# A change to a kernel

A Trainium2 kernel in Tile for eight cores. Each change is traced through the code before it is run; then its result is given, and at the end why.

## The inputs

From the reference program:

~~~python
kernel_name = 'mk_sandwich_d1_jaxref_r4_15874d'
~~~

The reference program's inputs, by name, type and shape, before any split over the cores:

~~~text
L0_attn_x: bfloat16 [4, 512, 1024]
L0_attn_w_qkv: bfloat16 [1536, 1024]
L0_attn_b_qkv: bfloat16 [1536]
L0_attn_w_o: bfloat16 [1024, 1024]
L0_attn_b_o: bfloat16 [1024]
L0_ffn_gate_w: bfloat16 [8, 1024]
L0_ffn_base_w: bfloat16 [1024, 1024]
L0_ffn_base_b: bfloat16 [1024]
L0_ffn_lora_A: bfloat16 [8, 16, 1024]
L0_ffn_lora_B: bfloat16 [8, 1024, 16]
~~~

## The kernel

This version passes the check below.

~~~python
import math
from contextlib import ExitStack
import ml_dtypes
import numpy as np
import concourse.bass as bass
import concourse.tile as tile
from concourse import mybir
from concourse.kernels.custom_comms.operand import DstId, remote_transfer
from concourse.libnrt import (
    PhysicalAddress,
    get_dma_mask_from_physical,
    logical_to_physical_core_id,
)
BF = mybir.dt.bfloat16
F32 = mybir.dt.float32
ACT = mybir.ActivationFunctionType
ALU = mybir.AluOpType
AX = mybir.AxisListType
GROUPS = [list(range(8))]
EPS = 1e-5
def input_shard_spec():
    return {
        "L0_attn_x": (("core_a", "core_b"), None, None),
        "L0_attn_w_o": (("core_a", "core_b", "hbm"), None),
        "L0_ffn_base_w": (("core_a", "core_b", "hbm"), None),
        "L0_ffn_lora_A": (("core_a", "core_b", "hbm"), None, None),
        "L0_ffn_lora_B": (None, ("core_a", "core_b", "hbm"), None),
    }
def _consts():
    p = np.arange(128)
    t = np.arange(512)
    inv = 1.0 / 10000.0 ** (np.arange(0, 32, 2, dtype=np.float32) / 32)
    ang = t[None, :].astype(np.float32) * inv[(p % 32) // 2][:, None]
    cos = np.cos(ang)
    sin = np.sin(ang) * np.where(p % 2 == 0, -1.0, 1.0)[:, None]
    perm = np.zeros((128, 128), np.float32)
    perm[p ^ 1, p] = 1.0
    ident = np.eye(128, dtype=np.float32)
    mask = np.zeros((128, 512), np.float32)
    mask[:, 384:] = np.where(p[None, :] > p[:, None], -1e30, 0.0)
    sel = np.zeros((128, 4, 128), np.float32)
    for j in range(4):
        sel[32 * j, j, :] = -1.0
    blk = (p[:, None] // 32 == np.arange(4)[None, :]).astype(np.float32)
    ones = np.ones((128, 128), np.float32)
    bc = np.zeros((128, 128), np.float32)
    bc[2:4, :] = 1.0
    parts = [ident, perm, ones, bc, cos, sin, blk, mask, sel.reshape(128, 512)]
    return np.concatenate(parts, 1).astype(ml_dtypes.bfloat16)
C_ID, C_PERM, C_ONE, C_BC, C_COS, C_SIN, C_BLK, C_END = np.cumsum(
    [0, 128, 128, 128, 128, 512, 512, 4]
).tolist()
SAFE = 63.0
def kernel(tc, ins, outs):
    nc = tc.nc
    out = outs[0]
    x = ins["L0_attn_x"]
    w_qkv, b_qkv = ins["L0_attn_w_qkv"], ins["L0_attn_b_qkv"]
    w_o, b_o = ins["L0_attn_w_o"], ins["L0_attn_b_o"]
    gate_w = ins["L0_ffn_gate_w"]
    base_w, base_b = ins["L0_ffn_base_w"], ins["L0_ffn_base_b"]
    lora_A, lora_B = ins["L0_ffn_lora_A"], ins["L0_ffn_lora_B"]
    scale = 1.0 / math.sqrt(32.0)
    of = out.rearrange("b s d -> (b s) d")
    ctab = nc.inline_tensor(_consts(), name="ctab")
    hs_sp = nc.sync.partition_id() % 2
    hs_pl = nc.gpsimd.partition_id() % 2
    with (
        tc.sbuf_pool(name="sb", bufs=1) as sb,
        tc.psum_pool(name="ps", bufs=2) as ps,
        nc.allow_low_precision("bf16 intermediates"),
        nc.allow_non_contiguous_dma("small weights"),
        ExitStack() as es,
        ExitStack() as early,
    ):
        ea = early.enter_context(tc.sbuf_pool(name="ea", bufs=1))
        wk = early.enter_context(tc.sbuf_pool(name="wk", bufs=2))
        nc.scalar.preload_act_table_set("natural_log_exp_and_others")
        xs = ea.tile([128, 4, 1024], BF, name="xs")
        ct = sb.tile([128, C_END], BF, name="ct")
        wq = ea.tile([128, 6, 1024], BF, name="wq")
        wor = ea.tile([128, 1024], BF, name="wor")
        wbs = ea.tile([128, 1024], BF, name="wbs")
        las = ea.tile([16, 1024], BF, name="las")
        lbs = ea.tile([128, 8, 16], BF, name="lbs")
        gws = ea.tile([8, 1024], BF, name="gws")
        w2 = ea.tile([2, 6, 128], BF, name="w2")
        bvb = ea.tile([128, 1], BF, name="bvb")
        brows = sb.tile([128, 2, 1024], BF, name="brows")
        xo = sb.tile([128, 2, 1024], BF, name="xo")
        def load_x(t, eng):
            eng.dma_start(out=xs[:, t, :], in_=x[0, t * 128 : (t + 1) * 128, :])
        def load_q(g):
            rows = w_qkv[bass.ds(hs_sp * 512, 512), :]
            nc.sync.dma_start(
                out=wq[:, g, :],
                in_=rows.rearrange("(j g d) i -> g j d i", j=4, g=4)[g],
            )
        epst = sb.tile([128, 1], F32, name="epst")
        warm = ea.tile([128, 512], BF, name="warm")
        nc.gpsimd.memset(warm[:], 1.0)
        nc.gpsimd.memset(epst[:], EPS)
        minus = sb.tile([128, 128], BF, name="minus")
        nc.gpsimd.memset(minus[:], -1.0)
        nc.scalar.dma_start(out=ct[:, 0:C_COS], in_=ctab[:, 0:C_COS])
        load_x(0, nc.sync)
        load_x(1, nc.scalar)
        def load_kv(i):
            nc.sync.dma_start(
                out=wq[:, 4 + i, :],
                in_=w_qkv[bass.ds(hs_sp * 128 + 1024 + 256 * i, 128), :],
            )
        load_kv(0)
        load_x(2, nc.sync)
        load_x(3, nc.scalar)
        load_q(0)
        nc.sync.dma_start(out=ct[:, C_COS:], in_=ctab[:, C_COS:C_END])
        load_kv(1)
        for g in range(1, 4):
            load_q(g)
        nc.sync.dma_start(out=wor[:], in_=w_o[:, :])
        nc.sync.dma_start(out=wbs[:], in_=base_w[:, :])
        nc.sync.dma_start(
            out=xo[:],
            in_=x[0, bass.ds(hs_sp * 256, 256), :].rearrange("(t p) d -> p t d", t=2),
        )
        nc.gpsimd.dma_start(
            out=w2[1:2, 0:4, :].rearrange("p g (j d) -> p g j d", j=4),
            in_=b_qkv[bass.ds(hs_pl * 512, 512)]
            .rearrange("(j g d) -> g j d", j=4, g=4)
            .unsqueeze(0),
        )
        nc.gpsimd.dma_start(
            out=w2[1:2, 4, :], in_=b_qkv[bass.ds(hs_pl * 128 + 1024, 128)].unsqueeze(0)
        )
        nc.gpsimd.dma_start(
            out=bvb[:], in_=b_qkv[bass.ds(hs_pl * 128 + 1280, 128)].unsqueeze(1)
        )
        nc.gpsimd.dma_start(out=las[:], in_=lora_A[0, :, :])
        nc.gpsimd.dma_start(out=gws[:], in_=gate_w[:, :])
        nc.gpsimd.dma_start(out=lbs[:], in_=lora_B[:, :, :].rearrange("e o r -> o e r"))
        for i, b in enumerate((b_o, base_b)):
            nc.gpsimd.dma_start(
                out=brows[:, i, :], in_=b[:].unsqueeze(0).to_broadcast([128, 1024])
            )
        ident = ct[:, C_ID : C_ID + 128]
        pack_o = ea.tile([128, 1024], BF, name="pack_o")
        pack_f = ea.tile([128, 1280], BF, name="pack_f")
        ag_o = sb.tile([128, 8, 1024], BF, name="ag_o")
        ag_f = sb.tile([128, 8, 1280], BF, name="ag_f")
        xa = sb.tile([128, 4, 256], BF, name="xa")
        groups = [range(a, b) for a, b in ((1, 2), (2, 3), (3, 4), (4, 6), (6, 8))]
        gath = [
            sb.tile([128, len(r), 1024], BF, name=f"gath{t}_{r[0]}")
            for t in range(2)
            for r in groups
        ]
        cc = es.enter_context(
            tc.collective(
                replica_groups=GROUPS,
                shared_outs=[ag_o[:], ag_f[:]]
                + [xa[:]]
                + [a[:] for a in gath],
                sems=13,
            )
        )
        s_ago, s_agf = cc.sems[0:2]
        s_xa, s_out = cc.sems[2], cc.sems[3:13]
        def mm(o, l, r, start=True, stop=True):
            nc.tensor.matmul(o, l, r, start=start, stop=stop, skip_group_check=True)
        def rsqrt(var, scl, name):
            rs = wk.tile([128, 2], F32, name="rs_" + name)
            nc.scalar.activation(
                out=rs[:, 0:1], in_=var, func=ACT.Ln, bias=epst[:], scale=scl
            )
            nc.scalar.activation(
                out=rs[:, 1:2], in_=rs[:, 0:1], func=ACT.Exp, scale=-0.5
            )
            return rs[:, 1:2]
        def ln_stats(halves, name):
            st = wk.tile([128, 2, 6], F32, name="st_" + name)
            for i, h in enumerate(halves):
                nc.vector.bn_stats(out=st[:, i, :], in_=h)
            mv = wk.tile([128, 2], F32, name="mv_" + name)
            nc.vector.bn_aggr(out=mv[:], in_=st[:].rearrange("p a b -> p (a b)"))
            return mv[:, 0:1], rsqrt(mv[:, 1:2], 1.0, name)
        kz = [ea.tile([128, 512], BF, name=f"kz{j}") for j in range(4)]
        wos = ea.tile([128, 2, 4, 128], BF, name="wos")
        iota = sb.tile([128, 8], F32, name="iota")
        xT = ea.tile([128, 8, 512], BF, name="xT")
        wqT = [ea.tile([128, 8, 128], BF, name=f"wqT{i}") for i in range(6)]
        vs = ea.tile([128, 4, 4, 33], BF, name="vs")
        bcol = sb.tile([128, 1], F32, name="bcol")
        qk = [ea.tile([128, 512], BF, name=f"qk{g}") for g in range(4)]
        sq = [ea.tile([128, 512], BF, name=f"sq{g}") for g in range(5)]
        cosr = ea.tile([128, 512], BF, name="cosr")
        sinr = ea.tile([128, 512], BF, name="sinr")
        mv4 = ea.tile([128, 4, 2], F32, name="mv4")
        rs4 = ea.tile([128, 4], F32, name="rs4")
        mc = ea.tile([128, 4, 4], BF, name="mc")
        msT = ea.tile([4, 512], BF, name="msT")
        kfull = ea.tile([128, 512], BF, name="kfull")
        def evac(eng, dst, src):
            if eng == "act":
                nc.scalar.copy(out=dst, in_=src)
            elif eng == "pool":
                nc.gpsimd.tensor_copy(out=dst, in_=src)
            else:
                nc.vector.tensor_copy(out=dst, in_=src)
        def turn(src, dst, eng, tag="t"):
            pt = ps.tile(
                [128, 8, 128], BF, name="pt", tag=tag, bufs=2 if tag == "t" else 1
            )
            for kt in range(8):
                nc.tensor.transpose(pt[:, kt, :], src(kt), ident)
            evac(eng, dst, pt[:])
        def turn_q(i, eng, tag="t"):
            turn(lambda kt: wq[:, i, kt * 128 : (kt + 1) * 128], wqT[i][:], eng, tag)
        def stats1(t):
            st = wk.tile([128, 2, 6], F32, name="st_ln1")
            for i in range(2):
                nc.vector.bn_stats(out=st[:, i, :], in_=xs[:, t, i * 512 : i * 512 + 512])
            nc.vector.bn_aggr(out=mv4[:, t, :], in_=st[:].rearrange("p a b -> p (a b)"))
        def columns():
            lv = wk.tile([128, 4], F32, name="lv")
            nc.scalar.activation(out=lv[:], in_=mv4[:, :, 1], func=ACT.Ln, bias=epst[:])
            nc.scalar.activation(out=rs4[:], in_=lv[:], func=ACT.Exp, scale=-0.5)
            nc.scalar.activation(out=mc[:, :, 1], in_=lv[:], func=ACT.Exp, scale=0.5)
            nc.vector.tensor_scalar(
                out=mc[:, :, 0], in0=mv4[:, :, 0], scalar1=-1.0, scalar2=None,
                op0=ALU.mult,
            )
            nc.vector.tensor_copy(out=mc[:, :, 2], in_=rs4[:])
            nc.vector.tensor_sub(out=mc[:, :, 3], in0=rs4[:], in1=mc[:, :, 2])
        def rows():
            pm = ps.tile([4, 512], BF, name="pm4", tag="t")
            for t in range(4):
                nc.tensor.transpose(pm[:, t * 128 : (t + 1) * 128], mc[:, t, :], ident)
            nc.vector.tensor_copy(out=msT[:], in_=pm[:])
            pr = ps.tile([128, 512], F32, name="prs", tag="t")
            mm(pr[:], ct[0:4, C_BC : C_BC + 128], msT[:])
            return pr
        def tables(pr):
            for dst, src in ((cosr, C_COS), (sinr, C_SIN)):
                nc.vector.tensor_mul(out=dst[:], in0=pr[:], in1=ct[:, src : src + 512])
        def row_sums(pw, i, g, first):
            for kt in range(8):
                mm(
                    pw[:, i, :], ct[:, C_ONE : C_ONE + 1], wqT[g][:, kt, :],
                    first and kt == 0, kt == 7,
                )
        def turn_x(t, eng, tag="t"):
            turn(
                lambda kt: xs[:, t, kt * 128 : (kt + 1) * 128],
                xT[:, :, t * 128 : (t + 1) * 128], eng, tag,
            )
        def proj_mm(pq, g, h, first):
            hs = slice(h * 256, (h + 1) * 256)
            for kt in range(8):
                mm(pq[:, hs], wqT[g][:, kt, :], xT[:, kt, hs], first and kt == 0, False)
        def proj_end(pq, g):
            mm(pq, w2[:, g, :], msT[0:2, :], False, True)
        def rope_in(pq, eng):
            qb = wk.tile([128, 512], BF, name="qb", bufs=3)
            evac(eng, qb[:], pq)
            return qb
        def rope_turn(qb):
            pr = ps.tile([128, 512], F32, name="pr", tag="t")
            mm(pr[:], ct[:, C_PERM : C_PERM + 128], qb[:])
            return pr
        def rope_cos(qb, eng):
            t1 = wk.tile([128, 512], BF, name="t1", bufs=3)
            eng.tensor_mul(out=t1[:], in0=qb[:], in1=cosr[:])
            return t1
        def rope_sin(pr):
            t2 = wk.tile([128, 512], BF, name="t2", bufs=3)
            nc.vector.tensor_mul(out=t2[:], in0=pr[:], in1=sinr[:])
            return t2
        def rope_sum(g, t1, t2):
            dst = qk[g] if g < 4 else kfull
            nc.vector.tensor_add(out=dst[:], in0=t1[:], in1=t2[:])
        def spread(js):
            for j in js:
                r = slice(32 * j, 32 * j + 32)
                nc.vector.tensor_copy(out=kz[j][r, :], in_=kfull[r, :])
        def square(g):
            src = qk[g] if g < 4 else kfull
            nc.gpsimd.tensor_mul(out=sq[g][:], in0=src[:], in1=src[:])
        wbc = ea.tile([128, 1024], BF, name="wbc")
        def centre():
            st = wk.tile([128, 2, 6], F32, name="st_b")
            for i in range(2):
                nc.vector.bn_stats(out=st[:, i, :], in_=wbs[:, i * 512 : (i + 1) * 512])
            mv = wk.tile([128, 2], F32, name="mv_b")
            nc.vector.bn_aggr(out=mv[:], in_=st[:].rearrange("p a b -> p (a b)"))
            nc.vector.tensor_scalar(
                out=wbc[:], in0=wbs[:], scalar1=mv[:, 0:1], scalar2=None,
                op0=ALU.subtract,
            )
        def big():
            return ps.tile([128, 2, 512], F32, name="pqb", tag="big")[:, 0, :]
        with tc.manual_schedule(
            engines={
                mybir.EngineType.PE, mybir.EngineType.Activation,
                mybir.EngineType.DVE, mybir.EngineType.Pool,
            }
        ):
            hs_pe = nc.tensor.partition_id() % 2
            def idle(n):
                wz = ps.tile([128, 512], F32, name="wz", tag="t")
                for i in range(n):
                    mm(wz[:], warm[:, 0:128], warm[:])
            idle(4)
            nc.gpsimd.memset(vs[:, :, :, 32], 1.0)
            nc.gpsimd.iota(
                iota[:], pattern=[[1, 8]], base=0, channel_multiplier=0,
                allow_small_or_imprecise_dtypes=True,
            )
            for j in range(4):
                nc.gpsimd.memset(kz[j][:], 0.0)
            for t in range(4):
                stats1(t)
            turn_x(0, "act")
            turn_x(1, "act")
            turn_q(4, "act", "o0")
            turn_x(2, "act")
            turn_x(3, "act", "o1")
            pqk, pq0 = big(), big()
            proj_mm(pqk, 4, 0, True)
            turn_q(0, "act")
            pwk = ps.tile([1, 2, 128], F32, name="pwk", tag="o0", bufs=1)
            row_sums(pwk, 0, 4, True)
            proj_mm(pqk, 4, 1, False)
            columns()
            nc.scalar.copy(out=w2[0:1, 4, :], in_=pwk[:, 0, :])
            prs = rows()
            proj_end(pqk, 4)
            tables(prs)
            qbk = rope_in(pqk, "act")
            pwq = ps.tile([1, 4, 128], F32, name="pwq", tag="o1", bufs=1)
            row_sums(pwq, 0, 0, True)
            nc.scalar.copy(out=w2[0:1, 0, :], in_=pwq[:, 0, :])
            proj_mm(pq0, 0, 0, True)
            t1k = rope_cos(qbk, nc.gpsimd)
            prk = rope_turn(qbk)
            t2k = rope_sin(prk)
            proj_mm(pq0, 0, 1, False)
            proj_end(pq0, 0)
            qb0 = rope_in(pq0, "act")
            t1q = rope_cos(qb0, nc.vector)
            prq = rope_turn(qb0)
            rope_sum(4, t1k, t2k)
            spread((0, 1))
            t2q = rope_sin(prq)
            rope_sum(0, t1q, t2q)
            spread((2, 3))
            turn_q(5, "act")
            row_sums(pwk, 1, 5, False)
            nc.scalar.copy(out=w2[0:1, 5, :], in_=pwk[:, 1, :])
            nc.gpsimd.tensor_copy(out=bcol[:], in_=bvb[:])
            square(4)
            square(0)
            for g in range(1, 4):
                turn_q(g, "act")
                row_sums(pwq, g, g, False)
            nc.scalar.copy(out=w2[0:1, 1:4, :], in_=pwq[:, 1:4, :])
            centre()
        def project(g, n):
            pq = ps.tile([128, 512], F32, name="pq", tag="t")
            for kt in range(8):
                mm(pq[:], wqT[g][:, kt, :], xT[:, kt, :], kt == 0, False)
                if kt % n == n - 1 and kt < 7:
                    yield
            proj_end(pq[:], g)
            qb = rope_in(pq[:], "dve")
            t1 = rope_cos(qb, nc.vector)
            yield
            yield
            rope_sum(g, t1, rope_sin(rope_turn(qb)))
            square(g)
        def packs():
            for a in range(2):
                nc.gpsimd.tensor_copy(
                    out=wos[:, a, :, :].rearrange("p g (j d) -> p g j d", j=4),
                    in_=wor[:, a * 512 : (a + 1) * 512].rearrange(
                        "p (j g d) -> p g j d", j=4, g=4
                    ),
                )
            turn(
                lambda i: wos[:, i // 4, i % 4, :],
                pack_o[:].rearrange("p (a b) -> p a b", a=8), "dve",
            )
            cc.remote_dma_broadcast_einops(
                ag_o[:], pack_o[:], remote_sem=s_ago, repeat="R p f -> S p R f"
            )
            yield
            turn(
                lambda kt: wbc[:, kt * 128 : (kt + 1) * 128],
                pack_f[:, 0:1024].rearrange("p (a b) -> p a b", a=8), "dve",
            )
            yield
            pt = ps.tile([128, 8, 128], BF, name="pt", tag="t")
            for kt in range(8):
                nc.tensor.transpose(
                    pt[:, 0, kt * 16 : (kt + 1) * 16],
                    las[:, kt * 128 : (kt + 1) * 128], ident[0:16, 0:16],
                )
                nc.tensor.transpose(
                    pt[:, 2, kt * 8 : (kt + 1) * 8],
                    gws[:, kt * 128 : (kt + 1) * 128], ident[0:8, 0:8],
                )
            nc.tensor.transpose(pt[:, 1, :], lbs[:].rearrange("p e r -> p (e r)"), ident)
            nc.vector.tensor_copy(
                out=pack_f[:, 1024:1280], in_=pt[:, 0:2, :].rearrange("p a b -> p (a b)")
            )
            nc.vector.tensor_copy(
                out=gT[:].rearrange("p a b -> p (a b)"), in_=pt[:, 2, 0:64]
            )
            cc.remote_dma_broadcast_einops(
                ag_f[:], pack_f[:], remote_sem=s_agf, repeat="R p f -> S p R f"
            )
            cc.wait_inc(s_ago, 16, acquire=[ag_o[:]])
            cc.wait_inc(s_agf, 16, acquire=[ag_f[:]])
        gT = sb.tile([128, 8, 8], BF, name="gT")
        aT = ea.tile([128, 2, 4, 256], BF, name="aT")
        def row_max(q, mT, mpad, cs):
            m32 = wk.tile([128, 4, 4], F32, name="m32", bufs=1)
            for qt in range(4):
                w = (qt + 1) * 128
                for j in range(4):
                    s = ps.tile([128, 512], F32, name="s", tag="t")
                    mm(s[:, 0:w], q[:, qt * 128 : w], kz[j][:, 0:w])
                    junk = wk.tile([128, 512], BF, name="junk", bufs=1)
                    nc.vector.tensor_tensor_reduce(
                        out=junk[:, 0:w], in0=s[:, 0:w], in1=cs[:, 512 - w : 512],
                        scale=1.0, scalar=-3e38, op0=ALU.add, op1=ALU.max,
                        accum_out=m32[:, qt, j : j + 1],
                    )
            nc.gpsimd.tensor_copy(
                out=mpad[:].rearrange("p q (j r) -> p q j r", j=4)[:, :, :, 0],
                in_=m32[:],
            )
            pm = ps.tile([128, 512], BF, name="pm", tag="t")
            for qt in range(4):
                nc.tensor.transpose(
                    pm[:, qt * 128 : (qt + 1) * 128], mpad[:, qt, :], ident
                )
            nc.vector.tensor_copy(out=mT[:], in_=pm[:])
        def scores(q, kt, jp, mT=None, cs=None):
            q0 = kt * 128
            w = 512 - q0
            pT = wk.tile([128, 2, 512], BF, name="pT", bufs=6)
            if mT is None:
                st = ps.tile([128, 2, 512], F32, name="st", tag="big")
            for jj in range(2):
                j = jp * 2 + jj
                if mT is not None:
                    s1 = ps.tile([128, 512], F32, name="s1", tag="t")
                    mm(s1[:, 0:w], kz[j][:, q0 : q0 + 128], q[:, q0:512], True, False)
                    mm(
                        s1[:, 0:w], cs[:, 512 + 128 * j : 640 + 128 * j],
                        mT[:, q0:512], False, True,
                    )
                    nc.scalar.activation(
                        out=pT[:, jj, 0:w], in_=s1[:, 0:w], func=ACT.Exp, scale=scale
                    )
                else:
                    mm(st[:, jj, 0:w], kz[j][:, q0 : q0 + 128], q[:, q0:512])
            if mT is None:
                nc.scalar.activation(
                    out=pT[:, :, 0:w], in_=st[:, :, 0:w], func=ACT.Exp, scale=scale
                )
            nc.gpsimd.affine_select(
                out=pT[:, :, 0:128], in_=pT[:, :, 0:128], pattern=[[0, 2], [1, 128]],
                compare_op=ALU.is_ge, fill=0.0, base=0, channel_multiplier=-1,
            )
            return pT
        def new_po():
            po = [ps.tile([128, 512], F32, name="po", tag=f"o{h}", bufs=1) for h in range(2)]
            return [t[:, 0:264].rearrange("p (t j e) -> p t j e", t=2, j=4) for t in po]
        def weigh(po, kt, jp, pT):
            for jj in range(2):
                j = jp * 2 + jj
                for qt in range(kt, 4):
                    mm(
                        po[qt // 2][:, qt % 2, j, 0:33],
                        pT[:, jj, (qt - kt) * 128 : (qt - kt + 1) * 128],
                        vs[:, kt, j, :],
                        kt == 0 and j == 0 and qt % 2 == 0, kt == qt,
                    )
        def normalise(po, h):
            rz = wk.tile([128, 2, 4], F32, name="rz")
            am = wk.tile([128, 2, 4, 32], BF, name="am")
            nc.vector.reciprocal(out=rz[:], in_=po[h][:, :, :, 32])
            nc.vector.tensor_mul(
                out=am[:], in0=po[h][:, :, :, 0:32],
                in1=rz[:].unsqueeze(3).to_broadcast([128, 2, 4, 32]),
            )
            return am
        def flip(dst, am):
            pa = ps.tile([128, 2, 128], BF, name="pa", tag="t")
            for i in range(2):
                nc.tensor.transpose(
                    pa[:, i, :], am[:, i, :, :].rearrange("p j d -> p (j d)"), ident
                )
            nc.vector.tensor_scalar(
                out=dst, in0=pa[:].rearrange("p a b -> p (a b)"),
                scalar1=bcol[:], scalar2=None, op0=ALU.add,
            )
        def check_norms():
            pn = ps.tile([128, 5, 4, 4], F32, name="pn", tag="t")
            for g in range(5):
                for t in range(4):
                    mm(
                        pn[:, g, t, :], sq[g][:, t * 128 : (t + 1) * 128],
                        ct[:, C_BLK : C_BLK + 4],
                    )
                yield
            n2 = sb.tile([128, 2], BF, name="n2")
            nc.vector.tensor_reduce(
                out=n2[:, 0:1], in_=pn[:, 0:4, :, :].rearrange("p a b c -> p (a b c)"),
                axis=AX.X, op=ALU.max,
            )
            nc.vector.tensor_reduce(
                out=n2[:, 1:2], in_=pn[:, 4, :, :].rearrange("p b c -> p (b c)"),
                axis=AX.X, op=ALU.max,
            )
            yield
            pn2 = ps.tile([1, 2, 128], BF, name="pn2", tag="t")
            for i in range(2):
                nc.tensor.transpose(pn2[:, i, :], n2[:, i : i + 1], ident)
            nm = sb.tile([1, 2], F32, name="nm")
            nc.vector.tensor_reduce(out=nm[:], in_=pn2[:], axis=AX.X, op=ALU.max)
            bound = sb.tile([1, 1], F32, name="bound")
            nc.vector.tensor_mul(out=bound[:], in0=nm[:, 0:1], in1=nm[:, 1:2])
            nc.vector.tensor_scalar(
                out=flag[:], in0=bound[:], scalar1=(SAFE / scale) ** 2, scalar2=None,
                op0=ALU.is_gt,
            )
        flag = sb.tile([1, 1], mybir.dt.int32, name="flag")
        def halves(tag):
            if tag == "o":
                return [
                    ps.tile([128, 512], F32, name="pbo", tag=f"o{n}", bufs=1)[:]
                    for n in range(2)
                ]
            b = ps.tile([128, 2, 512], F32, name="pbig", tag=tag)
            return [b[:, n, :] for n in range(2)]
        def wo_bias(py):
            for n in range(2):
                mm(py[n], ident, brows[:, 0, n * 512 : (n + 1) * 512], True, False)
        def wo_part(py, lhs, half, g, last):
            for n in range(2):
                mm(
                    py[n].rearrange("p (r o) -> p r o", r=4), lhs,
                    ag_o[:, 4 * n : 4 * n + 4, bass.ds((half * 4 + g) * 128, 128)],
                    False, last,
                )
        def wo_own(py, t, g):
            wo_part(
                py,
                aT[:, bass.ds(hs_pe, 1), g, t * 128 : (t + 1) * 128].rearrange(
                    "p a b -> p (a b)"
                ),
                hs_pe, g, False,
            )
        def wo_other(py, t, g):
            wo_part(py, xa[:, g, t * 128 : (t + 1) * 128], 1 - hs_pe, g, g == 3)
        steps = [(g, kt, jp) for g in range(4) for kt in range(4) for jp in range(2)]
        def chain(*gens):
            for g in gens:
                yield from g
                yield
        extra = chain(
            project(1, 4), project(2, 4), packs(), project(3, 3), check_norms()
        )
        with tc.manual_schedule(
            engines={mybir.EngineType.PE, mybir.EngineType.DVE}
        ):
            pTs, pos, flips = {}, {}, []
            def step_scores(i):
                g, kt, jp = steps[i]
                return scores(qk[g][:], kt, jp)
            for i in (0, 1):
                pTs[i] = step_scores(i)
            pv = ps.tile([128, 4, 128], F32, name="pv", tag="o0", bufs=1)
            for t in range(4):
                for kt in range(8):
                    mm(
                        pv[:, t, :], xT[:, kt, t * 128 : (t + 1) * 128],
                        wqT[5][:, kt, :], t == 0 and kt == 0, False,
                    )
                mm(
                    pv[:, t, :], msT[0:1, t * 128 : (t + 1) * 128], w2[0:1, 5, :],
                    False, True,
                )
            nc.vector.tensor_mul(
                out=vs[:, :, :, 0:32], in0=pv[:].rearrange("p t (j d) -> p t j d", j=4),
                in1=rs4[:].unsqueeze(2).unsqueeze(3).to_broadcast([128, 4, 4, 32]),
            )
            def weigh_step(i):
                g, kt, jp = steps[i]
                if g not in pos:
                    pos[g] = new_po()
                weigh(pos[g], kt, jp, pTs.pop(i))
                if jp == 1 and kt % 2:
                    flips.append((i + 3, aT[:, kt // 2, g, :], normalise(pos[g], kt // 2)))
            for i in range(len(steps)):
                if i + 2 < len(steps):
                    pTs[i + 2] = step_scores(i + 2)
                if i:
                    weigh_step(i - 1)
                next(extra, None)
                while flips and flips[0][0] <= i:
                    flip(*flips.pop(0)[1:])
            for _ in extra:
                pass
            py0 = halves("big")
            wo_bias(py0)
            weigh_step(len(steps) - 1)
            early_g = (0, 1)
            wo_own(py0, 0, 0)
            unsafe = nc.values_load(flag[:], min_val=0, max_val=1)
            for f in flips:
                flip(*f[1:])
            wo_own(py0, 0, 1)
        with tc.If(unsafe > 0):
            cs = ea.tile([128, 1024], BF, name="cs")
            nc.sync.dma_start(out=cs[:], in_=ctab[:, C_END:])
            mT = ea.tile([128, 512], BF, name="mT")
            mpad = ea.tile([128, 4, 128], BF, name="mpad")
            nc.gpsimd.memset(mpad[:], 0.0)
            qg = ea.tile([128, 512], BF, name="qg")
            ag = ea.tile([128, 2, 256], BF, name="ag")
            qa = ea.tile([128, 4, 512], BF, name="qa")
            for g in range(4):
                nc.vector.tensor_copy(out=qa[:, g, :], in_=qk[g][:])
            with tc.For_i(0, 4, 1) as g:
                nc.vector.tensor_copy(
                    out=qg[:], in_=qa[:, bass.ds(g, 1), :].rearrange("p a b -> p (a b)")
                )
                row_max(qg, mT, mpad, cs)
                po = new_po()
                for kt in range(4):
                    for jp in range(2):
                        weigh(po, kt, jp, scores(qg, kt, jp, mT, cs))
                for h in range(2):
                    flip(ag[:, h, :], normalise(po, h))
                nc.vector.tensor_copy(
                    out=aT[:, :, bass.ds(g, 1), :].rearrange("p h a b -> p h (a b)"),
                    in_=ag[:],
                )
            wo_bias(py0)
            for g in early_g:
                wo_own(py0, 0, g)
        for arm in tc.SwitchCoreId([mybir.EngineType.Pool], n=128):
            rank = arm.logical % 8
            base = arm.logical - rank
            dst = logical_to_physical_core_id(
                base + (rank ^ 1), arm.node_id_4, trn_type="TRN2"
            )
            pa = PhysicalAddress.from_phys(dst)
            free = get_dma_mask_from_physical(arm.pa.phys, dst)
            engines = [e for e in range(16) if free >> e & 1]
            cc.remote_dma_fused(
                [
                    remote_transfer(
                        dst_ids=[DstId(rid=pa.rid, pnc=pa.pnc)],
                        dma_engine_mask=sum(1 << e for e in engines[8 * i : 8 * i + 8]),
                        remote_sem=s_xa.sem,
                        src=aT[:, ~rank & 1, 2 * i : 2 * i + 2, :].rearrange(
                            "p a b -> p (a b)"
                        ),
                        dst=xa[:, 2 * i : 2 * i + 2, :].rearrange("p a b -> p (a b)"),
                    )
                    for i in range(2)
                ]
            )
        cc.wait_inc(s_xa, 16, acquire=[xa[:]])
        def store(ob, t):
            for arm in tc.SwitchCoreId(
                [mybir.EngineType.Pool, mybir.EngineType.SP], n=128
            ):
                rank = arm.logical % 8
                phys = [
                    logical_to_physical_core_id(
                        arm.logical - rank + r, arm.node_id_4, trn_type="TRN2"
                    )
                    for r in range(8)
                ]
                masks = [get_dma_mask_from_physical(p, phys[0]) for p in phys]
                if rank:
                    pa = PhysicalAddress.from_phys(phys[0])
                    i = [rank in r for r in groups].index(True)
                    cc.remote_dma_fused(
                        [
                            remote_transfer(
                                dst_ids=[DstId(rid=pa.rid, pnc=pa.pnc)],
                                dma_engine_mask=masks[rank],
                                remote_sem=s_out[len(groups) * t + i].sem,
                                src=ob[:],
                                dst=gath[len(groups) * t + i][:, rank - groups[i][0], :],
                            )
                        ]
                    )
                else:
                    nc.sync.dma_start(out=of[t * 128 : (t + 1) * 128, :], in_=ob[:])
                    for i, rs in enumerate(groups):
                        k = len(groups) * t + i
                        cc.wait_inc(
                            s_out[k],
                            sum(bin(masks[r]).count("1") for r in rs),
                            acquire=[gath[k][:]],
                        )
                        nc.sync.dma_start(
                            out=of[rs[0] * 256 : (rs[-1] + 1) * 256, :].rearrange(
                                "(r t p) d -> t p r d", t=2, p=128
                            )[t],
                            in_=gath[k][:],
                        )
        pys = [py0, None]
        c = [{}, {}]
        def rstd_of(var, bias, name):
            rs = wk.tile([128, 2], F32, name="rs_" + name)
            nc.scalar.activation(out=rs[:, 0:1], in_=var, func=ACT.Ln, bias=bias)
            nc.scalar.activation(
                out=rs[:, 1:2], in_=rs[:, 0:1], func=ACT.Exp, scale=-0.5
            )
            return rs
        def stats(parts, name):
            st = wk.tile([128, 2, 6], F32, name="st_" + name)
            for i, h in enumerate(parts):
                nc.vector.bn_stats(out=st[:, i, :], in_=h)
            mv = wk.tile([128, 2], F32, name="mv_" + name)
            nc.vector.bn_aggr(out=mv[:], in_=st[:].rearrange("p a b -> p (a b)"))
            return mv
        def stats_y(t):
            c[t]["mv1"] = stats(pys[t], "lny")
            c[t]["rs1"] = rstd_of(c[t]["mv1"][:, 1:2], epst[:], "lny")
        def residual(t):
            x1 = c[t]["x1"] = wk.tile([128, 1024], BF, name="x1")
            for n in range(2):
                ns = slice(n * 512, (n + 1) * 512)
                if t:
                    yb = wk.tile([128, 512], BF, name="yb")
                    nc.scalar.mul(out=yb[:], in_=pys[t][n], mul=c[t]["rs1"][:, 1:2])
                    nc.vector.tensor_add(out=x1[:, ns], in0=yb[:], in1=xo[:, t, ns])
                    continue
                nc.vector.scalar_tensor_tensor(
                    out=x1[:, ns], in0=pys[t][n], scalar=c[t]["rs1"][:, 1:2],
                    in1=xo[:, t, ns], op0=ALU.mult, op1=ALU.add,
                )
        def turn_x1(t, ns=(0, 1)):
            if 0 in ns:
                c[t]["x2T"] = [
                    wk.tile([128, 4, 128], BF, name=f"x2T{n}") for n in range(2)
                ]
            x2T = c[t]["x2T"]
            for n in ns:
                pt = ps.tile([128, 4, 128], BF, name="pt", tag="t")
                for i in range(4):
                    kt = 4 * n + i
                    nc.tensor.transpose(
                        pt[:, i, :], c[t]["x1"][:, kt * 128 : (kt + 1) * 128], ident
                    )
                nc.scalar.copy(out=x2T[n][:], in_=pt[:])
        def x2(t, kt):
            return c[t]["x2T"][kt // 4][:, kt % 4, :]
        def small(shape, dt, name):
            return ps.tile(shape, dt, name=name, tag="t")
        def small_mm(t):
            pl = c[t]["pl"] = small([128, 136], F32, "pl")
            for kt in range(8):
                mm(pl[:, 128:136], x2(t, kt), gT[:, kt, :], kt == 0, kt == 7)
                mm(
                    pl[:, 0:128].rearrange("p (e r) -> p e r", e=8), x2(t, kt),
                    ag_f[:, :, 1024 + kt * 16 : 1024 + kt * 16 + 16], False, kt == 7,
                )
        def stats_x(t):
            x1 = c[t]["x1"]
            mv = c[t]["mv2"] = stats([x1[:, 0:512], x1[:, 512:1024]], "ln2")
            rs = c[t]["rs2"] = rstd_of(mv[:, 1:2], epst[:], "ln2")
            sd = wk.tile([128, 1], F32, name="sd")
            nc.scalar.activation(out=sd[:], in_=rs[:, 0:1], func=ACT.Exp, scale=0.5)
            dg = c[t]["dg"] = wk.tile([128, 128], BF, name="dg")
            nc.scalar.mul(out=dg[:], in_=ident, mul=sd[:])
            e2 = c[t]["e2"] = wk.tile([128, 1], F32, name="e2")
            nc.vector.tensor_scalar(
                out=e2[:], in0=mv[:, 1:2], scalar1=EPS, scalar2=EPS,
                op0=ALU.add, op1=ALU.mult,
            )
            ps1 = c[t]["ps1"] = wk.tile([128, 1], F32, name="ps1")
            nc.vector.tensor_scalar(
                out=ps1[:], in0=c[t]["mv1"][:, 0:1], scalar1=c[t]["rs1"][:, 1:2],
                scalar2=-1.0, op0=ALU.mult, op1=ALU.mult,
            )
        def route(t):
            pc = wk.tile([128, 136], F32, name="pc")
            nc.vector.scalar_tensor_tensor(
                out=pc[:], in0=nsum[:], scalar=c[t]["mv2"][:, 0:1], in1=c[t]["pl"][:],
                op0=ALU.mult, op1=ALU.add,
            )
            lg = pc[:, 128:136]
            mx = wk.tile([128, 8], F32, name="mx")
            nc.vector.max(out=mx[:], in_=lg)
            gsc = wk.tile([128, 4], F32, name="gsc")
            nc.vector.tensor_sub(out=gsc[:, 0:1], in0=mx[:, 1:2], in1=mx[:, 0:1])
            nc.scalar.activation(
                out=gsc[:, 1:2], in_=gsc[:, 0:1], func=ACT.Exp,
                scale=c[t]["rs2"][:, 1:2],
            )
            ix = wk.tile([128, 8], mybir.dt.uint32, name="ix")
            nc.vector.max_index(out=ix[:], in_max=mx[:], in_values=lg)
            ixf = wk.tile([128, 2], F32, name="ixf")
            nc.vector.tensor_copy(out=ixf[:], in_=ix[:, 0:2])
            c[t]["route"] = pc, gsc, ixf
        def mix(t):
            pc, gsc, ixf = c[t]["route"]
            nc.vector.tensor_scalar(
                out=gsc[:, 2:3], in0=gsc[:, 1:2], scalar1=0.5, scalar2=0.5,
                op0=ALU.mult, op1=ALU.add,
            )
            wf = wk.tile([128, 2, 8], F32, name="wf")
            nc.vector.tensor_scalar(
                out=wf[:, 1, :], in0=iota[:], scalar1=ixf[:, 1:2],
                scalar2=gsc[:, 1:2], op0=ALU.is_equal, op1=ALU.mult,
            )
            nc.vector.reciprocal(out=gsc[:, 3:4], in_=gsc[:, 2:3])
            nc.vector.scalar_tensor_tensor(
                out=wf[:, 0, :], in0=iota[:], scalar=ixf[:, 0:1], in1=wf[:, 1, :],
                op0=ALU.is_equal, op1=ALU.add,
            )
            hs = c[t]["hs"] = wk.tile([128, 8, 16], BF, name="hs")
            nc.vector.scalar_tensor_tensor(
                out=hs[:], in0=pc[:, 0:128].rearrange("p (e r) -> p e r", e=8),
                scalar=gsc[:, 3:4],
                in1=wf[:, 0, :].unsqueeze(2).to_broadcast([128, 8, 16]),
                op0=ALU.mult, op1=ALU.mult,
            )
        def base_mm(t, n, kts=range(8)):
            if "pf" not in c[t]:
                c[t]["pf"] = [halves("big")[0] for n in range(2)] if t else halves("o")
            pf = c[t]["pf"]
            o3 = pf[n].rearrange("p (r o) -> p r o", r=4)
            for kt in kts:
                mm(
                    o3, x2(t, kt),
                    ag_f[:, 4 * n : 4 * n + 4, kt * 128 : (kt + 1) * 128], kt == 0, False,
                )
        def turn_h(t):
            ph = small([128, 128], BF, "ph")
            nc.tensor.transpose(ph[:], c[t]["hs"][:].rearrange("p e r -> p (e r)"), ident)
            hT = c[t]["hT"] = wk.tile([128, 128], BF, name="hT")
            nc.scalar.copy(out=hT[:], in_=ph[:])
        def bias_mm(t):
            for n in range(2):
                mm(
                    c[t]["pf"][n], c[t]["dg"][:],
                    brows[:, 1, n * 512 : (n + 1) * 512], False, False,
                )
        def lora_mm(t):
            for n in range(2):
                mm(
                    c[t]["pf"][n].rearrange("p (r o) -> p r o", r=4), c[t]["hT"][:],
                    ag_f[:, 4 * n : 4 * n + 4, 1152:1280], False, True,
                )
        def stats_f(t):
            mv = stats(c[t]["pf"], "lnf")
            rs = c[t]["rsf"] = rstd_of(mv[:, 1:2], c[t]["e2"][:], "lnf")
            k = c[t]["k"] = wk.tile([128, 2], F32, name="k")
            nc.vector.tensor_scalar(
                out=k[:, 0:1], in0=mv[:, 0:1], scalar1=-1.0, scalar2=None, op0=ALU.mult
            )
        def last(t):
            pf, x1, k, rs = (c[t][i] for i in ("pf", "x1", "k", "rsf"))
            on = [wk.tile([128, 512], BF, name=f"on{n}") for n in range(2)]
            ob = wk.tile([128, 1024], BF, name="ob")
            nc.scalar.mul(out=on[0][:], in_=pf[0], mul=rs[:, 1:2])
            nc.vector.scalar_tensor_tensor(
                out=on[1][:], in0=pf[1], scalar=rs[:, 1:2], in1=x1[:, 512:1024],
                op0=ALU.mult, op1=ALU.add,
            )
            nc.vector.tensor_scalar(
                out=k[:, 1:2], in0=k[:, 0:1], scalar1=rs[:, 1:2],
                scalar2=c[t]["ps1"][:], op0=ALU.mult, op1=ALU.add,
            )
            nc.scalar.activation(
                out=ob[:, 512:1024], in_=on[1][:], func=ACT.Identity, bias=k[:, 1:2]
            )
            c[t]["on"], c[t]["ob"] = on[0], ob
        def last_half(t):
            k, x1, on, ob = (c[t][i] for i in ("k", "x1", "on", "ob"))
            nc.vector.scalar_tensor_tensor(
                out=ob[:, 0:512], in0=on[:], scalar=k[:, 1:2], in1=x1[:, 0:512],
                op0=ALU.add, op1=ALU.add,
            )
            return ob
        nsum = sb.tile([128, 136], F32, name="nsum")
        manual = {
            mybir.EngineType.PE, mybir.EngineType.Activation, mybir.EngineType.DVE,
        }
        with tc.manual_schedule(engines=manual):
            for g in (2, 3):
                wo_own(py0, 0, g)
            pn = ps.tile([128, 136], F32, name="pn", tag="t")
            for kt in range(8):
                mm(pn[:, 128:136], minus[:], gT[:, kt, :], kt == 0, kt == 7)
                mm(
                    pn[:, 0:128].rearrange("p (e r) -> p e r", e=8), minus[:],
                    ag_f[:, :, 1024 + kt * 16 : 1024 + kt * 16 + 16], False, kt == 7,
                )
            nc.vector.tensor_copy(out=nsum[:], in_=pn[:])
            py1 = pys[1] = halves("big")
            wo_bias(py1)
            for g in range(4):
                wo_other(py0, 0, g)
            for g in range(4):
                wo_own(py1, 1, g)
            for g in range(2):
                wo_other(py1, 1, g)
        early.close()
        wk = late = es.enter_context(
            tc.sbuf_pool(name="late", bufs=2, reuse_waits="tile")
        )
        with tc.manual_schedule(engines=manual):
            stats_y(0)
            residual(0)
            turn_x1(0, (0,))
            wo_other(py1, 1, 2)
            turn_x1(0, (1,))
            wo_other(py1, 1, 3)
            small_mm(0)
            stats_x(0)
            stats_y(1)
            base_mm(0, 0)
            route(0)
            mix(0)
            residual(1)
            base_mm(0, 1, range(6))
            turn_h(0)
            turn_x1(1)
            base_mm(0, 1, range(6, 8))
            stats_x(1)
            bias_mm(0)
            lora_mm(0)
            small_mm(1)
            stats_f(0)
            base_mm(1, 0)
            route(1)
            last(0)
            ob = last_half(0)
            mix(1)
            base_mm(1, 1)
            bias_mm(1)
            turn_h(1)
            lora_mm(1)
        store(ob, 0)
        with tc.manual_schedule(engines=manual):
            stats_f(1)
            last(1)
            ob = last_half(1)
        store(ob, 1)
~~~

## The check

Each version is built for the chip and then run in the instruction-level simulator with its race detector on. The run must end, and the outputs must be finite and agree with the reference within bounds. A version can fail by a data race, a semaphore race, a deadlock, NaN or inf, wrong values, a read of memory that it has not written, or a refusal by the build. The simulator fills memory that was never written with NaN and refuses most reads of bytes that still belong to an earlier tile. Tile gives a tile its slot at its first write; tiles of one tag take their slots in the order in which the code first writes them, while other ready work may be reordered; a deadlock over slots is found when the kernel is built. The race detector takes semaphore waits and drains, with what follows from them, as order. Queue order serves between TensorE's matmuls and transposes, except in the row-tile case below; on another engine it does not order a compute instruction's write after an earlier compute instruction's read, whatever the distance. It also counts as data races, when nothing orders them, two engines on one PSUM bank and 32-partition quadrant, reads included; two matmuls from different row tiles of one tiling mode into one bank and quadrant; and two Pool instructions in which different Q7 cores both read or both write the same 16 partitions, the cores being counted from each operand's start partition. A wait on an engine's compute instruction covers its earlier compute instructions. Most reads of SBUF or PSUM bytes last written under another tensor's name are refused, padding included.

## Change 1, to the kernel above

~~~diff
--- before.py
+++ after.py
@@ -102,7 +102,7 @@
         nc.gpsimd.memset(epst[:], EPS)
         minus = sb.tile([128, 128], BF, name="minus")
         nc.gpsimd.memset(minus[:], -1.0)
-        nc.scalar.dma_start(out=ct[:, 0:C_COS], in_=ctab[:, 0:C_COS])
+        nc.sync.dma_start(out=ct[:, 0:C_COS], in_=ctab[:, 0:C_COS])
         load_x(0, nc.sync)
         load_x(1, nc.scalar)
         def load_kv(i):
@@ -125,24 +125,25 @@
             in_=x[0, bass.ds(hs_sp * 256, 256), :].rearrange("(t p) d -> p t d", t=2),
         )
         nc.gpsimd.dma_start(
-            out=w2[1:2, 0:4, :].rearrange("p g (j d) -> p g j d", j=4),
+            out=w2[1:2, 1:5, :].rearrange("p g (j d) -> p g j d", j=4),
             in_=b_qkv[bass.ds(hs_pl * 512, 512)]
             .rearrange("(j g d) -> g j d", j=4, g=4)
             .unsqueeze(0),
         )
         nc.gpsimd.dma_start(
-            out=w2[1:2, 4, :], in_=b_qkv[bass.ds(hs_pl * 128 + 1024, 128)].unsqueeze(0)
+            out=w2[1:2, 0, :], in_=b_qkv[bass.ds(hs_pl * 128 + 1024, 128)].unsqueeze(0)
         )
         nc.gpsimd.dma_start(
             out=bvb[:], in_=b_qkv[bass.ds(hs_pl * 128 + 1280, 128)].unsqueeze(1)
         )
-        nc.gpsimd.dma_start(out=las[:], in_=lora_A[0, :, :])
-        nc.gpsimd.dma_start(out=gws[:], in_=gate_w[:, :])
-        nc.gpsimd.dma_start(out=lbs[:], in_=lora_B[:, :, :].rearrange("e o r -> o e r"))
-        for i, b in enumerate((b_o, base_b)):
-            nc.gpsimd.dma_start(
-                out=brows[:, i, :], in_=b[:].unsqueeze(0).to_broadcast([128, 1024])
-            )
+        def late_loads():
+            nc.gpsimd.dma_start(out=las[:], in_=lora_A[0, :, :])
+            nc.gpsimd.dma_start(out=gws[:], in_=gate_w[:, :])
+            nc.gpsimd.dma_start(out=lbs[:], in_=lora_B[:, :, :].rearrange("e o r -> o e r"))
+            for i, b in enumerate((b_o, base_b)):
+                nc.gpsimd.dma_start(
+                    out=brows[:, i, :], in_=b[:].unsqueeze(0).to_broadcast([128, 1024])
+                )
         ident = ct[:, C_ID : C_ID + 128]
         pack_o = ea.tile([128, 1024], BF, name="pack_o")
         pack_f = ea.tile([128, 1280], BF, name="pack_f")
@@ -243,12 +244,20 @@
         def tables(pr):
             for dst, src in ((cosr, C_COS), (sinr, C_SIN)):
                 nc.vector.tensor_mul(out=dst[:], in0=pr[:], in1=ct[:, src : src + 512])
-        def row_sums(pw, i, g, first):
+        csum = ea.tile([128, 6], BF, name="csum")
+        def slot(g):
+            return (g + 1) % 5 if g < 5 else 5
+        def row_sums(g, eng):
+            pc = ps.tile([128, 1], F32, name="pcs", tag="t")
+            i = slot(g)
             for kt in range(8):
-                mm(
-                    pw[:, i, :], ct[:, C_ONE : C_ONE + 1], wqT[g][:, kt, :],
-                    first and kt == 0, kt == 7,
-                )
+                mm(pc[:], wqT[g][:, kt, :], ct[:, C_ONE : C_ONE + 1], kt == 0, kt == 7)
+            evac(eng, csum[:, i : i + 1], pc[:])
+            return i
+        def sum_rows(i, eng):
+            pw = ps.tile([1, 128], BF, name="pwr", tag="t")
+            nc.tensor.transpose(pw[:], csum[:, i : i + 1], ident)
+            evac(eng, w2[0:1, i, :], pw[:])
         def turn_x(t, eng, tag="t"):
             turn(
                 lambda kt: xs[:, t, kt * 128 : (kt + 1) * 128],
@@ -259,7 +268,7 @@
             for kt in range(8):
                 mm(pq[:, hs], wqT[g][:, kt, :], xT[:, kt, hs], first and kt == 0, False)
         def proj_end(pq, g):
-            mm(pq, w2[:, g, :], msT[0:2, :], False, True)
+            mm(pq, w2[:, (g + 1) % 5, :], msT[0:2, :], False, True)
         def rope_in(pq, eng):
             qb = wk.tile([128, 512], BF, name="qb", bufs=3)
             evac(eng, qb[:], pq)
@@ -305,19 +314,11 @@
                 mybir.EngineType.DVE, mybir.EngineType.Pool,
             }
         ):
-            hs_pe = nc.tensor.partition_id() % 2
             def idle(n):
                 wz = ps.tile([128, 512], F32, name="wz", tag="t")
                 for i in range(n):
                     mm(wz[:], warm[:, 0:128], warm[:])
             idle(4)
-            nc.gpsimd.memset(vs[:, :, :, 32], 1.0)
-            nc.gpsimd.iota(
-                iota[:], pattern=[[1, 8]], base=0, channel_multiplier=0,
-                allow_small_or_imprecise_dtypes=True,
-            )
-            for j in range(4):
-                nc.gpsimd.memset(kz[j][:], 0.0)
             for t in range(4):
                 stats1(t)
             turn_x(0, "act")
@@ -327,44 +328,56 @@
             turn_x(3, "act", "o1")
             pqk, pq0 = big(), big()
             proj_mm(pqk, 4, 0, True)
-            turn_q(0, "act")
-            pwk = ps.tile([1, 2, 128], F32, name="pwk", tag="o0", bufs=1)
-            row_sums(pwk, 0, 4, True)
+            row_sums(4, "act")
+            columns()
+            turn_q(0, "dve", "o0")
             proj_mm(pqk, 4, 1, False)
-            columns()
-            nc.scalar.copy(out=w2[0:1, 4, :], in_=pwk[:, 0, :])
             prs = rows()
+            sum_rows(slot(4), "act")
             proj_end(pqk, 4)
             tables(prs)
             qbk = rope_in(pqk, "act")
-            pwq = ps.tile([1, 4, 128], F32, name="pwq", tag="o1", bufs=1)
-            row_sums(pwq, 0, 0, True)
-            nc.scalar.copy(out=w2[0:1, 0, :], in_=pwq[:, 0, :])
+            row_sums(0, "act")
+            for j in range(4):
+                nc.gpsimd.memset(kz[j][:], 0.0)
+            late_loads()
             proj_mm(pq0, 0, 0, True)
             t1k = rope_cos(qbk, nc.gpsimd)
+            sum_rows(slot(0), "act")
             prk = rope_turn(qbk)
             t2k = rope_sin(prk)
             proj_mm(pq0, 0, 1, False)
             proj_end(pq0, 0)
+            hs_pe = nc.tensor.partition_id() % 2
             qb0 = rope_in(pq0, "act")
             t1q = rope_cos(qb0, nc.vector)
+            turn_q(5, "act", "o0")
             prq = rope_turn(qb0)
             rope_sum(4, t1k, t2k)
             spread((0, 1))
             t2q = rope_sin(prq)
             rope_sum(0, t1q, t2q)
             spread((2, 3))
-            turn_q(5, "act")
-            row_sums(pwk, 1, 5, False)
-            nc.scalar.copy(out=w2[0:1, 5, :], in_=pwk[:, 1, :])
+            turn_q(1, "act", "o1")
+            row_sums(5, "act")
+            sum_rows(slot(5), "act")
+            row_sums(1, "act")
+            sum_rows(slot(1), "act")
+            nc.gpsimd.memset(vs[:, :, :, 32], 1.0)
+            nc.gpsimd.iota(
+                iota[:], pattern=[[1, 8]], base=0, channel_multiplier=0,
+                allow_small_or_imprecise_dtypes=True,
+            )
             nc.gpsimd.tensor_copy(out=bcol[:], in_=bvb[:])
             square(4)
             square(0)
-            for g in range(1, 4):
-                turn_q(g, "act")
-                row_sums(pwq, g, g, False)
-            nc.scalar.copy(out=w2[0:1, 1:4, :], in_=pwq[:, 1:4, :])
             centre()
+        def prepare(g):
+            turn_q(g, "dve")
+            yield
+            row_sums(g, "dve")
+            yield
+            sum_rows(slot(g), "dve")
         def project(g, n):
             pq = ps.tile([128, 512], F32, name="pq", tag="t")
             for kt in range(8):
@@ -572,7 +585,8 @@
                 yield from g
                 yield
         extra = chain(
-            project(1, 4), project(2, 4), packs(), project(3, 3), check_norms()
+            prepare(2), project(1, 4), project(2, 4), prepare(3), packs(),
+            project(3, 4), check_norms(),
         )
         with tc.manual_schedule(
             engines={mybir.EngineType.PE, mybir.EngineType.DVE}
~~~

### Trace

1. The hunks in order.
 - The `ct[:, 0:C_COS]` load moves from the scalar queue to the sync queue.
 - The bias DMAs fill `w2[1:2, 1:5, :]` for q and `w2[1:2, 0, :]` for k.
 - The loads of `las`, `gws`, `lbs` and `brows` move into `late_loads()`.
 - `row_sums` now writes a [128,1] PSUM tile `pcs` (tag t) and a column of the new `csum`. `sum_rows` transposes that column into `pwr` (tag t) and copies it to `w2[0:1, i, :]`. `slot(g)` is new.
 - `proj_end` reads `w2[:, (g + 1) % 5, :]`.
 - `hs_pe` and the Pool memsets and iota move. `pwk` and `pwq` go away. `turn_q(0)` and `turn_q(5)` use o0, and `turn_q(1)` uses o1.
 - `turn_q(2)` and `turn_q(3)` leave the first block for a generator `prepare(g)`.
 - `extra` becomes prepare(2), project(1,4), project(2,4), prepare(3), packs, project(3,4), check_norms.

2. The constant load: `idle(4)` needs only `warm`. The first readers of `ident` are the transposes in `turn_x(0, ...)`, which follow the DMA in the code, and Tile inserts the wait. The columns 0:512 are the same. Closed.

3. Do the w2 slots agree? slot(0..3) = 1,2,3,4, slot(4) = 0 and slot(5) = 5. The bias DMA puts q groups g=0..3 in slots 1..4 and k in slot 0. `proj_end` uses (g+1)%5, giving 1,2,3,4 for q and 0 for k. The v term reads `w2[0:1, 5, :]`, on partition 0 only, so the unfilled `w2[1:2, 5]` is never read. Closed by `return (g + 1) % 5 if g < 5 else 5`.

4. Legality of the new sums: `mm(pc[:], wqT[g][:, kt, :], ct[:, C_ONE : C_ONE + 1], ...)` has a [128,128] stationary operand and a [128,1] moving one. The output is [128,1] fp32 with start at kt 0, so each row of out is the sum over the 128 contraction rows, added over eight kt. The column at 256 belongs to `ones`. `csum` is an SBUF bf16 column written by ScalarE or VectorE. The transpose input `csum[:, i : i + 1]` gives [1,128] bf16 in PSUM: unit step, even count, bank start, so by the Trainium skill's PSUM page every pair is an aligned word. Rounding was bf16 on entry to w2 before as well. Legal.

5. Can the slots deadlock in the first block? Tag t has two slots, and the tiles in order are wz, four evacuated turns and sums, pm4, prs, pwr, pcs(0), pwr, prk, prq and so on.
 - `pwr` for k follows `prs`: pm4's slot is freed by the DVE copy to `msT`, which precedes `tables` on DVE and needs only PE work already issued.
 - pcs(0) takes the slot of prs or pwr, freed by DVE `tables` or the Act copy.
 - For o0, `turn_q(4)` is evacuated by Act, `turn_q(0)` by DVE after `columns`, and `turn_q(5)` by Act after qb0. None waits on a later PE instruction.
 - o1 holds turn_x(3), then turn_q(1).
 No cycle appears.

6. Pool order: `memset(kz[j])` still precedes `spread((0, 1))` in the code. `late_loads()` precedes every reader (`packs`, `wo_bias`, `bias_mm`). The `vs[:, :, :, 32]` memset comes before the second block's `weigh`. `iota` is read only in `mix`. `hs_pe` is first used in `wo_own`, after its new place. All close.

7. The inputs of each project: project(1) reads wqT[1] and w2 slot 2, written by `turn_q(1, "act", "o1")` and `sum_rows(slot(1), "act")`. project(2) follows prepare(2), and project(3) follows prepare(3). Those inputs are written before use.

8. Does the longer `extra` still write each `qk[g]` before its scores? The loop body runs, in order, `pTs[i + 2] = step_scores(i + 2)`, `weigh_step(i - 1)`, `next(extra, None)`. There are 8 steps per g, so `steps[8]` is (1,0,0), and it is read at i=6 before that trip's `next`. At that point extra has been advanced six times, at i=0..5. Nothing advances it before the loop.

9. Counting calls. prepare(2) has two yields plus the chain's own yield:
 - i=0 `turn_q`
 - i=1 `row_sums`
 - i=2 `sum_rows`, then the chain's `yield`
 project(1,4) with n=4 yields at kt=3, then twice after `rope_cos`:
 - i=3: kt 0..3
 - i=4: kt 4..7, `proj_end`, `rope_in`, `rope_cos`, first bare yield
 - i=5: from the first bare yield to the second
 - i=6: `rope_sum(g, t1, rope_sin(rope_turn(qb)))` and `square`
 So `rope_sum(1, ...)` is emitted in call 7, at i=6, after `step_scores(8)` in the same trip.

10. Is there another writer of `qk[1]`? Its only writers are the `rope_sum` calls, through `dst = qk[g] if g < 4 else kfull`. The first block calls it for 4 and 0 only. So `mm(st[:, jj, 0:w], kz[j][:, q0 : q0 + 128], q[:, q0:512])` for step 8, kt=0, w=512, reads all 512 columns of a tile with no write before it. PE is under manual_schedule, so these two matmuls also sit ahead of the `rope_turn` matmul for g=1 on the same queue. The write cannot slip in front. Dependencies follow program order, so the later DVE add is at best a write after that read.

11. Check against the passing order: there project(1,4) came first, its four calls fell at i=0..3, and `rope_sum(1)` preceded the read at i=6 by three trips. The three calls of prepare(2) use up that margin and leave it one call short.

12. The other groups:
 - project(2) uses calls 8..11 (i=7..10), and qk[2] is read from i=14.
 - prepare(3) uses i=11..13 and packs i=14..16.
 - project(3) uses i=17..20, and qk[3] is read from i=22.
 - check_norms takes seven calls, i=21..27, inside 32 trips.
 Only g=1 is late.

13. Weighing: the slot renumbering, the transposed sums and the moved loads all hold. The certain fault on every schedule is the score matmul of step 8, which reads `qk[1]` before its first write. Since a tile gets its slot only at its first write, the build could conceivably object, but the printed text shows no such refusal. What the code does establish is a read of memory never written. The forecast is a failure by that read, with NaN downstream as a consequence only if the read itself were let through.

Verdict before the run: it reads memory that it has not written, or goes out of bounds (chance of passing: 3 in 100).

### Result

The version read memory that it had not written, or went out of bounds.

~~~text
concourse.bass_interp.WorkerFailure: Worker process crashed during simulation: 1 (exit code 1), 2 (exit code 1), 3 (exit code 1), 4 (exit code 1), 5 (exit code 1), 6 (exit code 1), 7 (exit code 1), 8 (exit code 1)
Worker 1 raised RuntimeError: Attempt to read data for sbuf tensor qk1_181 (id: 52) accessed memory that's uninitialized
(The other workers' errors are in this exception's `raised`, and on stderr.)
~~~

## Trying a fix

Steps 9 and 10 found this fault: qk1_181 (id 52), reported by worker 1, is `qk[1]`, read by `step_scores(8)` one call before its `rope_sum`. `extra` must advance project(1) sooner; its inputs are ready, so it can precede `prepare(2)`.

~~~diff
--- before.py
+++ after.py
@@ -586,5 +586,5 @@
                 yield
         extra = chain(
-            prepare(2), project(1, 4), project(2, 4), prepare(3), packs(),
+            project(1, 4), prepare(2), project(2, 4), prepare(3), packs(),
             project(3, 4), check_norms(),
         )
~~~

project(1) now takes calls 1 to 4, at i=0..3, so `rope_sum(1)` precedes the read at i=6 by three trips. prepare(2) takes i=4..6 and project(2) still starts at i=7; all later groups keep their calls. The tiles of tag t are evacuated within the generators as before. The remaining risk is a race that the early stop hid in the moved loads or the new sums; none shows in the code. Chance of passing: 88 in 100.

The patched version passed the check.

The run confirms that the order is cured: `qk[1]` is written three trips before its read, and nothing that the early stop could have hidden fails the check (the patched version was not run on a chip). The fault is cured without added waits. Given up is only the place of `prepare(2)` ahead of project(1), which does not need it; the rest of the change stays.

## Why change 1 failed

The deciding rule comes from the check and the message: most reads of unwritten memory are refused, this score matmul's read of `qk[1]` among them. In the passing kernel `project(1, 4)` stood first in `chain`, and that protected the scores.

A chip would be harmed too (not run). By the Trainium skill's TensorE page MATMULs run in program order, and the `rope_turn` matmul that feeds the write is issued after the score matmuls, which would read whatever bytes lie there.

The trace in hindsight. The forecast was right, and by the real cause. Steps 8 to 10 decided it and hold. The calls of the later groups in step 12 hold as well, and the patched version leaves them at the same trips: it changes only which of `prepare(2)` and `project(1, 4)` takes i=0 and the calls after it, and both still end by i=6.

The aside in step 13 that the build "could conceivably object" was an open doubt; the result settles it, since the simulation ran and raised the error. No second fault was named, and the pass of the patched version shows none behind the first.

To carry over. When work is inserted ahead of a generator that one loop advances a call per trip, recount at which trip each tile is written, and compare with the trip that first reads it, minding which comes first inside the trip.
